# A change to a kernel

A Trainium2 kernel in raw Bass. Each change is traced through the code before it is run; then its result is given, and at the end why.

## The inputs

The reference program's inputs, by name, type and shape:

~~~text
x: float32 [16, 128, 512]
ctx_1024: float32 [16, 2048, 512]
L0_xattn_wq: float32 [512, 512]
L0_xattn_bq: float32 [512]
L0_xattn_wk: float32 [512, 512]
L0_xattn_bk: float32 [512]
L0_xattn_wv: float32 [512, 512]
L0_xattn_bv: float32 [512]
L0_xattn_wo: float32 [512, 512]
L0_xattn_bo: float32 [512]
L0_attn_in_proj_w: float32 [2048, 512]
L0_attn_conv_w: float32 [1024, 4]
L0_attn_conv_b: float32 [1024]
L0_attn_x_proj_w: float32 [64, 1024]
L0_attn_dt_proj_w: float32 [1024, 32]
L0_attn_dt_proj_b: float32 [1024]
L0_attn_A_log: float32 [1024, 16]
L0_attn_D: float32 [1024]
L0_attn_out_proj_w: float32 [512, 1024]
L0_attn_mlp_w1: float32 [2048, 512]
L0_attn_mlp_b1: float32 [2048]
L0_attn_mlp_w2: float32 [512, 2048]
L0_attn_mlp_b2: float32 [512]
L0_attn_norm1_w: float32 [512]
L0_ffn_cond: float32 [4, 2048, 256]
L0_ffn_mask: float32 [4, 2048]
L0_ffn_W_shared: float32 [512, 512]
L0_ffn_W_expert: float32 [512, 512]
L0_ffn_W_gate: float32 [512, 7]
L0_ffn_bias: float32 [512]
~~~

## The kernel

This version passes the check below. Parts that the changes do not touch are left out, as marked.

~~~python
from contextlib import ExitStack
import numpy as np
import concourse.bass as bass
from concourse import mybir
F32 = mybir.dt.float32
F32R = mybir.dt.float32r
ALU = mybir.AluOpType
ACT = mybir.ActivationFunctionType
AX = mybir.AxisListType
P = 128
LN_EPS = 1e-5
RMS_EPS = 1e-6
# ... lines 13 to 24 left out
def cross_attention(nc, x, wq_t, bq, ctx_t, wk_t, wv_t, bk, bv, bo, q_dram, attn_dram, x_dram, heads, semaphores):
# ... lines 26 to 43 left out
    group = 4
    q_steps = batches // group
    T = group * queries
    assert q_steps == 4 and x.shape == (batches, queries, width)
    with ExitStack() as ctx:
# ... lines 49 to 66 left out
        ident = sb("a_ident", [P, P])
# ... lines 68 to 84 left out
        xn = prob_sums[:]
# ... lines 86 to 109 left out
        xn_ready, turned = sem("q_xn_ready"), sem("q_turned")
# ... lines 111 to 126 left out
        def run_sync(sp):
# ... lines 128 to 138 left out
            for dst, src in ((bq_sb, bq), (bk_sb, bk), (bv_sb, bv)):
                sp.dma_start(dst[:], src).then_inc(bias_loaded, 16)
# ... lines 141 to 145 left out
            sp.wait_ge(xn_ready, 1)
# ... lines 147 to 150 left out
            sp.wait_ge(xn_ready, 2)
# ... lines 152 to 179 left out
            def store_last():
# ... lines 181 to 185 left out
            return store_last, wait_for_scores
        def run_gpsimd(pool):
            pool.memset(ident[:], 0.0).then_inc(ident_ready, 1)
# ... lines 189 to 199 left out
            def make_rstd(i):
                pool.wait_ge(moments_ready, i + 1)
                pool.tensor_tensor(rstd[:], moments[:, :, 1], eps[:], ALU.add).then_inc(rstd_ready, 1)
                pool.wait_ge(rstd_ready, i * 2 + 1)
                pool.tensor_tensor(rstd[:], rstd[:], minus_half[:], ALU.pow).then_inc(rstd_ready, 1)
            def add_bo(i):
                pool.wait_ge(x_tile_loaded, (i + 1) * 16)
                pool.tensor_tensor(x_tile, x_tile, bo_rows[:], ALU.add).then_inc(bo_added, 1)
# ... lines 208 to 222 left out
        def run_scalar(act):
# ... lines 224 to 244 left out
            def batch(i):
                for s in range(blocks):
# ... lines 247 to 251 left out
                    for r in range(per_block):
# ... lines 253 to 257 left out
                        act.copy(v_sb[:, s * per_block + r, :], value_bank(s, r)).then_inc(v_ready, 1)
                for t in range(tiles):
# ... lines 260 to 266 left out
                    if t == 0:
                        act.wait_ge(proj_ready, (i + 1) * blocks * 2 * chunks)
                        act.copy(v_sb[:, tiles - 1, :], value_bank(blocks - 1, per_block - 1)).then_inc(v_ready, 1)
            with act.Fori(0, batches) as i:
                batch(i)
        def run_vector(dve):
# ... lines 273 to 286 left out
            def normalise(i):
# ... lines 288 to 302 left out
                ins.then_inc(xn_ready, 1)
# ... lines 304 to 341 left out
            def divide(i, g):
# ... lines 343 to 351 left out
                dve.tensor_tensor(out_sb[:, g, :], out_sb[:, g, :], bv_sb[:, g:g + 1].to_broadcast([P, queries]),
                                  ALU.add).then_inc(attn_ready, 1)
            def add_up(i, u):
# ... lines 355 to 359 left out
                else:
                    dve.wait_ge(summed, i * sum_units + u - 2 + 1 + 4)
                    dve.tensor_tensor(part, part, probs[:, u % 4], ALU.add).then_inc(summed, 1)
# ... lines 363 to 397 left out
            def divide_last():
# ... lines 399 to 401 left out
        def run_tensor(pe):
            pe.sem_inc(pv_done, 2)
            pe.wait_ge(ident_ready, 6)
            def turn_queries(i):
                pe.wait_ge(xn_ready, i + 1)
# ... lines 407 to 439 left out
            def project(out, products, part=None):
                steps = [(lhs(k), rhs(k)) for lhs, rhs in products for k in range(chunks)]
# ... lines 442 to 488 left out
            def turn_neg_max(i):
                pe.wait_ge(pad_ready, i + 1)
                for g in range(chunks):
                    ins = pe.transpose(misc[:, g * P:(g + 1) * P],
                                       neg_max_pad[:, g * row_tiles:(g + 1) * row_tiles, :].rearrange(
                                           "p j d -> p (j d)"), ident[:])
                ins.then_inc(pad_turned, 1)
            def score_tile(i, t):
# ... lines 497 to 508 left out
                for g in range(chunks):
                    for n, (k_part, q_part) in enumerate(((k_hi, q_hi), (k_hi, q_lo), (k_lo, q_hi))):
                        for j in range(row_tiles):
                            last = g == chunks - 1 and n == 2
                            ins = pe.matmul(banks[j][:, g * queries:(g + 1) * queries], k_part[head_rows(j), g, ts],
                                            q_part[head_rows(j), g, :], start=False, stop=last,
                                            tile_position=(j * hd, 0))
                            if last and j == row_tiles - 1:
# ... lines 517 to 547 left out
            def batch(i, first, last):
# ... lines 549 to 568 left out
                if not last:
# ... lines 570 to 581 left out
        return run_sync, run_gpsimd, run_scalar, run_vector, run_tensor, attention_done
def mamba(nc, x, attn_dram, wo_t, w_in_t, conv_w, conv_b, w_x_t, w_dt_t, dt_b, a_log, d_skip,
# ... lines 584 to 589 left out
    chunks, inner_chunks = width // P, inner // P
    group = 2
    steps = batches // group
    T = group * seq
    pairs = inner_chunks // 2
# ... lines 595 to 598 left out
    half = inner_chunks // 2
    LAST_PAIR_AT = units - groups
    assert seq == P and inner_chunks == 2 * chunks == 8 and rows == 64 and pairs == 4 and taps == 4
    assert steps % 2 == 0 and rank % 32 == 0
# ... lines 603 to 606 left out
    POOL_LOW = (26, 31)
    POOL_DT_H0 = 30
    ACT_LOG1, ACT_SQUARES, ACT_XN, ACT_XN_T, ACT_SCALE, ACT_TAP, ACT_U = 1, 8, 6, 7, 13, (11, 12, 14, 16), 17
# ... lines 610 to 617 stand in the diff
    C_BEHIND = 2
    bc_dram = nc.dram_tensor("bc_scratch", (steps, 2 * states, T), F32).ap()
    with ExitStack() as ctx:
# ... lines 621 to 626 left out
        xn = sb("b_xn", [P, 2, group, width])
        conv_w_sb, conv_b_sb = sb("b_conv_w", [P, inner_chunks, taps]), sb("b_conv_b", [P, inner_chunks])
        a_neg, d_sb = sb("b_a", [P, inner_chunks, states]), sb("b_d", [P, inner_chunks])
        ident = sb("b_ident", [P, P])
# ... lines 631 to 639 left out
        w_x = sb("b_w_x", [P, inner_chunks, rows])
# ... lines 641 to 645 left out
        u = sb("b_u", [P, 2, inner_chunks, T])
        gate_even = sb("b_gate_even", [P, inner_chunks, T])
        dt = sb("b_dt", [P, 2, inner_chunks, T])
        dt_u = sb("b_dt_u", [P, inner_chunks, T])
# ... lines 650 to 652 left out
        mix = sb("b_mix", [P, group, width])
        norm_sb = sb("b_norm", [P, width])
        spare = sb("b_spare", [P, group * width])
        w_out = sb("b_w_out", [P, inner_chunks, width])
        gate = (gate_even, sb("b_gate_odd", [P, inner_chunks, T]))
        e_neg = (x1[:].rearrange("p b d -> p (b d)"), mix[:].rearrange("p b d -> p (b d)"))
# ... lines 659 to 661 left out
        work = psum("b_work", [P, 3, 512])
# ... lines 663 to 669 left out
        xn_ready, turned, xn_t_ready = sem("b_xn_ready"), sem("b_turned_ready"), sem("b_xn_t_ready")
# ... lines 671 to 680 left out
        dt_ready, dt_u_ready = sem("b_dt_ready"), sem("b_dt_u_ready")
# ... lines 682 to 687 left out
        out_ready, sum_ready = sem("b_out_ready"), sem("b_sum_ready")
        squared, weighted, zm_ready, zm_stored = (sem("b_squared"), sem("b_weighted"), sem("b_zm_ready"),
                                                  sem("b_zm_stored"))
# ... lines 691 to 703 left out
        def on_pool(i):
            return POOL_C_LAST if i == steps - 1 else POOL_C
# ... lines 706 to 711 left out
        def run_steps(eng, front, body, finish):
            front(0, 0)
            body(0, 0, True, False)
            for i in range(1, steps - 1):
                body(i, i % 2, False, False)
            body(steps - 1, 1, False, True)
            finish()
        def run_sync(sp, store_last, wait_for_scores, load_first):
            sp.sem_inc(zm_stored, 32)
# ... lines 721 to 735 left out
            for dst, src in ((w_x[:], w_x_t.rearrange("(k p) o -> p k o", p=P)),
                             (w_dt[0:rank, :], w_dt_t), (w_dt[rank:rank + 1, :], dt_b),
                             (a_neg[:], a_log), (d_sb[:], d_skip)):
                sp.dma_start(dst, src).then_inc(loaded, 16)
# ... lines 740 to 742 left out
            store_last()
            sp.dma_start(norm_sb[:], norm_w.partition_broadcast(P)).then_inc(out_loaded, 16)
            sp.dma_start(w_out[:], w_out_t.rearrange("(k p) o -> p k o", p=P)).then_inc(out_loaded, 16)
            def store_x1(j):
                sp.wait_ge(xn_ready, j + 1)
# ... lines 748 to 762 left out
            def body(i, par, first, last):
                j = i + 1
                if not last:
                    sp.wait_ge(dt_ready, i * 2 + 1)
# ... lines 767 to 773 left out
                if not last:
                    store_x1(j)
                else:
                    sp.wait_ge(dt_ready, i * 2 + 1)
                    sp.wait_ge(z_product, steps * pairs)
                    load_first(lambda unit: sp.wait_ge(scanned, i * units + unit + 1),
                               lambda unit: sp.wait_ge(summed, i * units + unit + 1 + 4))
                if not first:
                    sp.wait_ge(zm_ready, i)
                    sp.dma_start(zm_v[i - 1], mix[:]).then_inc(zm_stored, 16)
                if not last:
# ... lines 785 to 788 left out
            def finish():
                sp.wait_ge(summed, steps * units + 4)
            run_steps(sp, front, body, finish)
# ... lines 792 to 800 stand in the diff
            pool.wait_ge(ready, 1)
            pool.affine_select(out=ident[:], in_=ident[:], compare_op=ALU.not_equal, fill=1.0, base=0,
                               pattern=[[-1, P]], channel_multiplier=1).then_inc(ready, 1)
# ... lines 804 to 810 left out
            def make_rstd(n, out, variance, eps, done):
                pool.tensor_tensor(out[:], variance, eps[:], ALU.add).then_inc(done, 1)
# ... lines 813 to 821 left out
            def weigh_out(t):
# ... lines 823 to 825 left out
                pool.tensor_tensor(mix[:], mix[:], norm_sb[:].unsqueeze(1).to_broadcast([P, group, width]),
# ... lines 827 to 830 left out
            def make_dt(j, par, h):
                pool.wait_ge(log_ready, j * 2 + h + 1)
                pool.tensor_tensor(dt_half(par, h), dt_half(par, h), e_round[h], ALU.add).then_inc(log_added, 1)
                pool.wait_ge(log_added, j * 2 + h + 1)
                pool.tensor_tensor(dt_half(par, h), dt_half(par, h), e_neg[h], ALU.add).then_inc(dt_ready, 1)
# ... lines 836 to 840 left out
            def make_dt_u(j, par, p):
                pool.wait_ge(dt_ready, j * 2 + p // 2 + 1)
# ... lines 843 to 848 left out
            def body(i, par, first, last):
                j = i + 1
                for m in range(units):
# ... lines 852 to 873 left out
                    if not last:
# ... lines 875 to 881 left out
                    else:
                        in_last_step(m)
            run_steps(pool, front, body, lambda: None)
# ... lines 885 to 897 stand in the diff
                    act.activation(squares, mix[:, b, :], ACT.Square, scale=float(width) ** -0.5,
                                   accum_out=mean_sq[:, b:b + 1]).then_inc(squared, 1)
                    act.wait_ge(squared, t * group + b + 1)
            def scale_out(t):
                act.wait_ge(weighted, t + 1)
                for b in range(group):
                    ins = act.activation(mix[:, b, :], mix[:, b, :], ACT.Copy, scale=out_rstd[:, b:b + 1])
                ins.then_inc(zm_ready, 1)
            def layernorm(j, par):
                act.wait_ge(shift_ready, j * 2 + 2)
                if j >= 2:
                    act.wait_ge(sum_ready, (j - 1) * group)
                for b in range(group):
                    ins = act.activation(xn[:, par, b, :], x1[:, b, :], ACT.Identity, bias=shift_ln[:, b:b + 1],
                                         scale=rstd[:, b:b + 1])
                ins.then_inc(xn_ready, 1)
            def take_turned(j):
                for b in range(group):
                    act.wait_ge(turned, j * group + b + 1)
                    act.copy(xn_t[:, :, b * P:(b + 1) * P],
                             work[:, b, :].rearrange("p (k t) -> p k t", t=P)).then_inc(xn_t_ready, 1)
            def tap(j, par, n):
                act.wait_ge(x_product, j * pairs + n + 1)
                for cc in range(2):
                    c = 2 * n + cc
                    ins = act.activation(u[:, par, c, :], work[:, x_bank(n), cc * T:(cc + 1) * T], ACT.Identity,
# ... lines 924 to 931 left out
            def take_z(j, par, n):
                act.wait_ge(z_product, j * pairs + n + 1)
                act.copy(gate[par][:, 2 * n:2 * n + 2, :],
                         work[:, z_bank(n), :].rearrange("p (c t) -> p c t", t=T)).then_inc(z_taken, 1)
# ... lines 936 to 938 left out
            def take_dbc(j, first):
# ... lines 940 to 942 left out
                act.copy(dt_low[0:rank, :], work[0:rank, 0, 0:T])
                act.copy(bc_rows[rank:rows, :], work[rank:rows, 0, 0:T]).then_inc(dbc_ready, 1)
            def take_t(j, par, h):
# ... lines 946 to 948 left out
                else:
                    act.wait_ge(zm_stored, (j + 1) * 16)
                both = work[:, 0:2, :].rearrange("p r c -> p (r c)")
# ... lines 952 to 989 left out
            def body(i, par, first, last):
                j = i + 1
                for m in range(units):
# ... lines 993 to 1003 left out
                    if m % (units // 2) == 0:
                        act.wait_ge(dt_ready, i * 2 + p // 2 + 1)
                    slot = decay[:, m % 2].rearrange("p (q t) -> p q t", t=seq)
                    act.copy(slot[:, :, 0], zeros[:])
# ... lines 1008 to 1015 left out
                    if m == ACT_GATE:
                        silu_gate(i, par)
                    if first:
# ... lines 1019 to 1026 stand in the diff
                            scale_out(i - 1)
                    if last:
                        in_last_step(m)
# ... lines 1030 to 1045 left out
                        round_sum(j, ACT_ROUND.index(m))
                    if m == ACT_LOG0:
                        log(j, 0)
# ... lines 1049 to 1058 stand in the diff
            dve.sem_inc(y_ready, 1)
            dve.wait_ge(ready, 7)
            def add_heads(j, b, bank):
# ... lines 1062 to 1064 left out
                dve.tensor_tensor(x1[:, b, :], work[:, bank, :], x1[:, b, :], ALU.add).then_inc(x1_ready, 1)
# ... lines 1066 to 1069 left out
            def convolve(j, par, n):
                dve.wait_ge(tap_ready, j * pairs + n + 1)
                for shift in range(1, taps):
                    for cc in range(2):
                        c = 2 * n + cc
                        out = by_batch(u[:, par, c, :])[:, :, shift:]
                        src = by_batch(work[:, x_bank(n), cc * T:(cc + 1) * T])[:, :, 0:seq - shift]
                        ins = dve.scalar_tensor_tensor(out, src, conv_w_sb[:, c, taps - 1 - shift:taps - shift], out,
                                                       ALU.mult, ALU.add)
# ... lines 1079 to 1084 left out
            def first_dt(j, par):
                dve.wait_ge(log_ready, j * 2 + 1)
                dve.tensor_tensor(dt_half(par, 0), dt_half(par, 0), e_round[0], ALU.add).then_inc(log_added, 1)
                dve.wait_ge(log_added, j * 2 + 1)
                dve.tensor_tensor(dt_half(par, 0), dt_half(par, 0), e_neg[0], ALU.add).then_inc(dt_ready, 1)
                dve.wait_ge(dt_ready, j * 2 + 1)
# ... lines 1091 to 1093 left out
            def end_pair(i, par, p):
                dve.wait_ge(summed, i * units + (p + 1) * groups + 4)
                dve.wait_ge(gate_ready, i + 1)
# ... lines 1097 to 1102 stand in the diff
                    add_heads(j, b, 2 - b)
                divide_last()
                dve.wait_ge(x_half_loaded, X_HALF_LOADED)
# ... lines 1106 to 1113 left out
            def body(i, par, first, last):
                j = i + 1
                chain.base, chain.n = (i + 1) * FRONT_LINKS, 0
                for m in range(units):
# ... lines 1118 to 1122 left out
                    dve.tensor_tensor_scan(state, decay[:, m % 2], increments,
                                           0.0, ALU.mult, ALU.add).then_inc(scanned, 1)
# ... lines 1125 to 1129 left out
                    if m not in on_pool(i):
                        dve.wait_ge(scanned, i * units + m + 1)
                        if p == 0:
                            dve.wait_ge(bc_loaded[g], i * 32 + 32)
                        dve.tensor_tensor(drive[:, m % 4],
# ... lines 1135 to 1140 stand in the diff
                        add_heads(j, DVE_X1.index(m), 2)
                    if m in DVE_CONV:
                        convolve(j, 1 - par, DVE_CONV.index(m))
# ... lines 1144 to 1149 stand in the diff
            pe.wait_ge(wo_loaded, WO_LOADED)
            def project_heads(j, b, first):
                if b == 0:
# ... lines 1153 to 1157 left out
                for g in range(chunks):
                    ins = pe.matmul(work[:, 2 - b if first else 2, :], attn[:, b, g, :], wo[:, g, :], start=(g == 0),
                                    stop=(g == chunks - 1))
                ins.then_inc(o_ready, 1)
            def turn(j, par):
                pe.wait_ge(xn_ready, j + 1)
                if j >= 2:
                    pe.wait_ge(sum_ready, (j - 1) * group)
                for b in range(group):
                    for k in range(chunks):
                        ins = pe.transpose(work[:, b, k * P:(k + 1) * P], xn[:, par, b, k * P:(k + 1) * P], ident[:])
                    ins.then_inc(turned, 1)
            def project_in(bank, cc, col):
                for k in range(chunks):
                    ins = pe.matmul(work[:, bank, cc * T:(cc + 1) * T], w_in[:, k, col:col + P],
# ... lines 1173 to 1191 left out
            def project_x(j, par):
                pe.wait_ge(u_ready, j + 1)
                for c in range(inner_chunks):
                    ins = pe.matmul(work[0:rows, 0, 0:T], w_x[:, c], u[:, par, c, :],
                                    start=(c == 0), stop=(c == inner_chunks - 1))
                ins.then_inc(dbc_product, 1)
            def project_dt(j, h):
# ... lines 1199 to 1203 left out
                for c in range(half):
                    col = (h * half + c) * P
                    ins = pe.matmul(work[:, c // 2, (c % 2) * T:(c % 2 + 1) * T], w_dt[:, col:col + P],
                                    dt_low[:], start=True, stop=True)
                ins.then_inc(dt_product, 1)
            def project_out(i, par, p, last):
                pe.wait_ge(y_ready, i * pairs + p + 2)
# ... lines 1211 to 1223 stand in the diff
                for b in range(group):
                    project_heads(j, b, True)
                values_last()
# ... lines 1227 to 1241 left out
            def body(i, par, first, last):
                j = i + 1
                for m in range(units):
# ... lines 1245 to 1248 left out
                    for s in range(SG):
                        ins = pe.matmul(y_ps[:], ident[:], drive[:, m % 4, s].rearrange("p c t -> p (c t)"),
# ... lines 1251 to 1254 left out
                    if not last:
# ... lines 1256 to 1268 left out
                    if m in PE_OUT:
                        project_out(i, par, PE_OUT.index(m), last)
            run_steps(pe, front, body, lambda: None)
            def sum_added(eng):
                eng.wait_ge(sum_ready, steps * group)
            return lambda: project_out(steps - 1, 1, pairs - 1, True), sum_added
        return run_sync, run_gpsimd, run_scalar, run_vector, run_tensor
def feed_forward(nc, x1_dram, zm_dram, w1_t, b1, w2_t, b2, norm_w, w_gate, w_shared_t, w_expert_t, bias, out, semaphores):
    batches, _, width = x1_dram.shape
    hidden = w2_t.shape[0]
    gates = w_gate.shape[1]
    chunks, hidden_chunks = width // P, hidden // P
    group = 2
    steps = batches // group
    T = group * P
# ... lines 1284 to 1289 stand in the diff
    PE_TURN, PE_GATE, PE_SHARED, PE_EXPERT = 6, 8, (9, 12), (11, 13)
    ACT_SQUARES, ACT_XF, ACT_EXP, ACT_SCALE = 1, 7, 10, 2
    ACT_EXPERTS = (12, 13, 14, 15)
    ACT_HIGH, POOL_LOW, LATE = (8, 9, 10, 11, 12, 13, 14, 15), (14, 17, 20, 23), 25
    DVE_ADD, DVE_X2, DVE_XF, DVE_LOW, DVE_GATE, DVE_WEIGHTS, DVE_OUT = 0, 3, 5, 7, 9, 11, (11, 14)
    with ExitStack() as ctx:
# ... lines 1296 to 1301 left out
        mix = sb("c_mix", [P, group, width])
        b2_sb, norm_sb, bias_sb = sb("c_b2", [P, width]), sb("c_norm", [P, width]), sb("c_bias", [P, width])
        w_g, w_g_parts = sb("c_w_g", [P, chunks, gates]), sb("c_w_g_parts", [P, chunks, 2, 8], F32R)
# ... lines 1305 to 1312 left out
        with nc.sbuf_tensor("c_w1_raw", [P, chunks, hidden], F32) as w1_raw:
            pass
        w1_lo = sb("c_w1_lo", [P, chunks, hidden], F32R)
        ident = sb("c_ident", [P, P])
# ... lines 1317 to 1322 left out
        with nc.sbuf_tensor("c_w2_raw", [P, hidden_chunks, width], F32) as w2_raw:
# ... lines 1324 to 1326 left out
        with nc.sbuf_tensor("c_w_s_raw", [P, chunks, width], F32) as w_s_raw:
# ... lines 1328 to 1330 left out
        with nc.sbuf_tensor("c_w_e_raw", [P, chunks, width], F32) as w_e_raw:
            pass
        w_e_lo = sb("c_w_e_lo", [P, chunks, width], F32R)
        with nc.sbuf_tensor("c_squares", [P, width], F32) as squares_raw:
# ... lines 1335 to 1337 left out
        with nc.sbuf_tensor("c_h", [P, 4, T], F32) as h:
# ... lines 1339 to 1346 left out
        ring = psum("c_ring", [P, 2, 512])
# ... lines 1348 to 1351 left out
        consts_loaded, experts_loaded = sem("c_consts_loaded"), sem("c_experts_loaded")
# ... lines 1353 to 1371 left out
        def run_steps(eng, body):
            body(0, 0, True, False)
            for i in range(1, steps - 1):
                body(i, i % 2, False, False)
            body(steps - 1, 1, False, True)
# ... lines 1377 to 1397 left out
        def high_w1(act, m):
            if m in ACT_HIGH:
                n = ACT_HIGH.index(m)
                act.wait_ge(w1_loaded[n % 2], (n // 2 + 1) * 16)
                act.copy(w1_hi[:, :, piece_cols(n)], w1_raw[:, :, piece_cols(n)]).then_inc(w1_high, 1)
        def low_w1(pool, n):
            cols = piece_cols(n)
            pool.wait_ge(w1_high, n + 1)
            pool.tensor_tensor(w1_lo[:, :, cols], w1_raw[:, :, cols], w1_hi[:, :, cols].bitcast(F32),
                               ALU.subtract).then_inc(w1_split, 1)
# ... lines 1408 to 1429 stand in the diff
                if not last:
                    sp.wait_ge(mix_ready, i * group + group)
                    sp.dma_start(zm[:, 1 - par], zm_v[i + 1]).then_inc(zm_loaded, 16)
                sp.wait_ge(ffn_taken, i * group + 1)
                sp.dma_start(out_v[i - 1], out_sb[:]).then_inc(out_stored, 16)
                sp.wait_ge(out_stored, (i + 1) * 16)
                sp.dma_start(x1[:], x1_v[i]).then_inc(x1_loaded, 16)
            run_steps(sp, body)
            for b in range(group):
                sp.wait_ge(ffn_taken, (steps - 1) * group + b + 2)
                sp.dma_start(out_v[steps - 1, :, b], out_sb[:, b]).then_inc(out_stored, 16)
            sp.wait_ge(out_stored, 16 * (steps + group))
        CONSTS_LOADED, EXPERTS_LOADED = 3 * 16, 3 * 16
        def run_gpsimd(pool, weigh_last):
            pool.memset(ident[:], 0.0).then_inc(ready, 1)
# ... lines 1445 to 1449 left out
            pool.affine_select(out=ident[:], in_=ident[:], compare_op=ALU.not_equal, fill=1.0, base=0,
# ... lines 1451 to 1468 left out
            def low_gate():
                pool.wait_ge(w_g_split, 2)
                pool.tensor_tensor(w_g_parts[:, :, 1, 0:gates], w_g[:], w_g_parts[:, :, 0, 0:gates].bitcast(F32),
                                   ALU.subtract).then_inc(w_g_split, 1)
            def low_experts():
                for e, (raw, hi, lo) in enumerate(((w_s_raw, w_s_hi, w_s_lo), (w_e_raw, w_e_hi, w_e_lo))):
# ... lines 1475 to 1479 left out
            def make_rstd(n, out, variance, eps, done, at=slice(0, group)):
                pool.tensor_tensor(out[:, at], variance, eps[:, at], ALU.add).then_inc(done, 1)
# ... lines 1482 to 1491 left out
            def body(t, par, first, last):
                pool.wait_ge(consts_loaded, CONSTS_LOADED)
                pool.wait_ge(zm_turned, (t + 1) * group)
                pool.tensor_tensor(zm[:, par], zm[:, par], b2_sb[:].unsqueeze(1).to_broadcast([P, group, width]),
                                   ALU.add).then_inc(zm_biased, 1)
# ... lines 1497 to 1500 left out
                if last:
# ... lines 1502 to 1508 left out
        def run_scalar(act, take_last_squares, scale_last):
            act.sem_inc(h_ready, 2)
            def take_zm(i):
                for b in range(group):
                    act.wait_ge(zm_turned, i * group + b + 1)
                    act.copy(zm_hi[:, :, b * P:(b + 1) * P],
                             turned_ps[:, b, :].rearrange("p (k t) -> p k t", t=P)).then_inc(zm_hi_ready, 1)
            def take_squares(t):
                for b in range(group):
                    act.wait_ge(mix_ready, t * group + b + 1 + group)
                    act.activation(squares, mix[:, b, :], ACT.Square, scale=float(width) ** -0.5,
                                   accum_out=mean_sq[:, b:b + 1]).then_inc(squared, 1)
                    act.wait_ge(squared, t * group + b + 1)
            def take_xf(t):
                for b in range(group):
                    act.wait_ge(xf_turned, t * group + b + 1)
                    cols, turned = slice(b * P, (b + 1) * P), turned_ps[:, b, :].rearrange("p (k t) -> p k t", t=P)
                    act.copy(xf_hi[:, :, cols], turned).then_inc(xf_hi_ready, 1)
# ... lines 1527 to 1532 left out
            def high_w2(n):
                act.wait_ge(w2_loaded[n % 2], (n // 2 + 1) * 16)
                act.copy(w2_hi[:, piece_rows(n), :], w2_raw[:, piece_rows(n), :]).then_inc(w2_high_late, 1)
            def high_expert(n):
                act.wait_ge(experts_loaded, EXPERTS_LOADED)
                raw, hi = ((w_s_raw, w_s_hi), (w_e_raw, w_e_hi))[n // 2]
                ks = slice(n % 2 * 2, n % 2 * 2 + 2)
                act.copy(hi[:, ks, :], raw[:, ks, :]).then_inc(experts_high, 1)
            def high_gate():
                act.wait_ge(w_g_split, 1)
                act.copy(w_g_parts[:, :, 0, 0:gates], w_g[:]).then_inc(w_g_split, 1)
# ... lines 1544 to 1546 left out
            def body(i, par, first, last):
                for m in range(hidden_chunks):
# ... lines 1549 to 1562 left out
                    if m == ACT_SQUARES:
                        take_squares(i - 1)
# ... lines 1565 to 1568 left out
                if not last:
                    take_zm(i + 1)
            def tail(t):
                take_squares(t)
                take_xf(t)
                for b in range(group):
                    act.wait_ge(logits_ready, t + b + 1)
                    act.activation(exps[:, b, :], top[:, b, :], ACT.Exp, bias=neg_top[:, b:b + 1],
# ... lines 1577 to 1583 stand in the diff
            dve.sem_inc(ffn_taken, 1)
            dve.wait_ge(ready, 6)
            TAIL_LINKS = group + 11
# ... lines 1587 to 1603 left out
            def add_mlp(t, par):
# ... lines 1605 to 1607 left out
                for b in range(group):
                    dve.tensor_tensor(mix[:, b, :], acc[:, b, :], zm[:, par, b, :], ALU.add).then_inc(mix_ready, 1)
            def make_x2(t):
                dve.wait_ge(rms_ready, t * 2 + 2)
                for b in range(group):
                    ins = dve.scalar_tensor_tensor(mix[:, b, :], mix[:, b, :], rms_rstd[:, b:b + 1], norm_sb[:],
# ... lines 1614 to 1616 left out
                dve.tensor_tensor(mix[:], mix[:], x1[:], ALU.add).then_inc(x2_ready, 1)
                dve.wait_ge(x2_ready, t + 1)
                for b in range(group):
                    ins = dve.bn_stats(stats[:, b, :], mix[:, b, :])
# ... lines 1621 to 1625 left out
            def make_xf(t):
                dve.wait_ge(rstd_ready, t * 2 + 2)
                dve.wait_ge(out_stored, t * 16 + 16)
                for b in range(group):
                    ins = dve.tensor_scalar(xf[:, b, :], mix[:, b, :], moments[:, b, 0:1], rstd[:, b:b + 1],
# ... lines 1631 to 1633 left out
                chain(dve.tensor_tensor(mix[:], mix[:], bias_sb[:].unsqueeze(1).to_broadcast([P, group, width]),
                                        ALU.add))
# ... lines 1636 to 1640 left out
            def take_gate(t):
# ... lines 1642 to 1644 left out
                dve.tensor_tensor(logits[:, :, 0:gates], logits[:, :, 0:gates], parts[:, :, 1, 0:gates], ALU.add
# ... lines 1646 to 1652 left out
            def weigh(t):
# ... lines 1654 to 1657 left out
                chain(dve.tensor_reduce(two_sum[:], two[:], AX.X, ALU.add))
                chain(dve.reciprocal(two_sum[:], two_sum[:]))
                chain(dve.tensor_tensor(two[:], two[:], two_sum[:].unsqueeze(2).to_broadcast([P, group, 2]), ALU.mult))
                chain(dve.tensor_reduce(token_weight[:], two[:], AX.X, ALU.add))
            def finish(t, b):
                dve.wait_ge(ffn_ready, t * group + b + 1)
                chain(dve.scalar_tensor_tensor(out_sb[:, b, :], experts_ps[:, 1, :], token_weight[:, b:b + 1],
                                               mix[:, b, :], ALU.mult, ALU.add))
                dve.tensor_tensor(out_sb[:, b, :], out_sb[:, b, :], experts_ps[:, 0, :], ALU.add
# ... lines 1667 to 1672 stand in the diff
                    chain.base, chain.n = (i - 1) * TAIL_LINKS, 0
                for m in range(hidden_chunks):
                    split_h(i, m)
# ... lines 1676 to 1694 left out
                if not last:
                    split_zm(i + 1)
            def tail(t, par):
                ones = [slice(b, b + 1) for b in range(group)]
                def add(b):
# ... lines 1700 to 1702 left out
                    dve.tensor_tensor(mix[:, b, :], acc[:, b, :], zm[:, par, b, :], ALU.add).then_inc(mix_ready, 1)
                def sum_up(b):
                    dve.wait_ge(rms_ready, (t + b) * 2 + 2)
                    chain(dve.scalar_tensor_tensor(mix[:, b, :], mix[:, b, :], rms_rstd[:, b:b + 1], norm_sb[:],
                                                   ALU.mult, ALU.mult))
                    dve.wait_ge(x1_loaded, t * 16 + 16)
                    dve.tensor_tensor(mix[:, b, :], mix[:, b, :], x1[:, b, :], ALU.add).then_inc(x2_ready, 1)
                def measure(b):
                    dve.wait_ge(x2_ready, t + b + 1)
                    chain(dve.bn_stats(stats[:, b, :], mix[:, b, :]))
                    dve.memset(wait_taker[:], 0.0)
                    dve.bn_aggr(moments[:, b, :], stats[:, b, :]).then_inc(moments_ready, 1)
                def normalise(b):
                    dve.wait_ge(rstd_ready, (t + b) * 2 + 2)
                    dve.wait_ge(out_stored, t * 16 + 16)
                    dve.tensor_scalar(xf[:, b, :], mix[:, b, :], moments[:, b, 0:1], rstd[:, b:b + 1],
                                      ALU.subtract, ALU.mult).then_inc(xf_ready, 1)
                def add_bias(b):
                    dve.wait_ge(xf_ready, t + b + 1)
                    chain(dve.tensor_tensor(mix[:, b, :], mix[:, b, :], bias_sb[:], ALU.add))
                def choose(b):
# ... lines 1724 to 1726 left out
                    dve.tensor_tensor(logits[:, b, 0:gates], logits[:, b, 0:gates], parts[:, 1, 0:gates], ALU.add
# ... lines 1728 to 1732 left out
                def weigh_one(b):
# ... lines 1734 to 1737 left out
                    chain(dve.tensor_reduce(two_sum[:, ones[b]], two[:, b, :], AX.X, ALU.add))
                    chain(dve.reciprocal(two_sum[:, ones[b]], two_sum[:, ones[b]]))
                    chain(dve.tensor_tensor(two[:, b, :], two[:, b, :], two_sum[:, ones[b]].to_broadcast([P, 2]), ALU.mult))
                    chain(dve.tensor_reduce(token_weight[:, ones[b]], two[:, b, :], AX.X, ALU.add))
                def finish_one(b):
                    shared_ps, expert_ps = tail_banks(b)
                    dve.wait_ge(ffn_ready, t * group + 2 * b + 1)
                    chain(dve.scalar_tensor_tensor(out_sb[:, b, :], expert_ps, token_weight[:, b:b + 1], mix[:, b, :],
                                                   ALU.mult, ALU.add))
                    dve.wait_ge(ffn_ready, t * group + 2 * b + 2)
                    dve.tensor_tensor(out_sb[:, b, :], out_sb[:, b, :], shared_ps, ALU.add).then_inc(ffn_taken, 1)
                add(0)
                add(1)
# ... lines 1751 to 1765 left out
            chain.base, chain.n = (steps - 1) * TAIL_LINKS, 0
            tail(steps - 1, 1)
        def run_tensor(pe, project_last_out, sum_added):
            pe.sem_inc(h_used, 4)
            pe.wait_ge(ready, 6)
            def turn_zm(i, par, waits):
# ... lines 1772 to 1774 left out
                for b in range(group):
                    for k in range(chunks):
                        ins = pe.transpose(turned_ps[:, b, k * P:(k + 1) * P], zm[:, par, b, k * P:(k + 1) * P],
                                           ident[:])
# ... lines 1779 to 1805 left out
            def turn_xf(t):
                pe.wait_ge(xf_ready, t + 1)
                for b in range(group):
                    for k in range(chunks):
                        ins = pe.transpose(turned_ps[:, b, k * P:(k + 1) * P], xf[:, b, k * P:(k + 1) * P], ident[:])
# ... lines 1811 to 1840 left out
            def body(i, par, first, last):
# ... lines 1842 to 1855 left out
                if last:
# ... lines 1857 to 1860 left out
            def tail(t):
# ... lines 1862 to 1868 left out
                def turn_one(b):
                    pe.wait_ge(xf_ready, t + b + 1)
                    for k in range(chunks):
                        ins = pe.transpose(turned_ps[:, b, k * P:(k + 1) * P], xf[:, b, k * P:(k + 1) * P], ident[:])
# ... lines 1873 to 1883 left out
                def products(out, b, steps_of, first, last):
                    for n, (a, w) in enumerate(steps_of):
                        for k in range(chunks):
                            ins = pe.matmul(out, a[:, k, b * P:(b + 1) * P], w[:, k, :], start=(first and n == 0 and k == 0),
                                            stop=(last and n == len(steps_of) - 1 and k == chunks - 1))
# ... lines 1889 to 1910 left out
            tail(steps - 1)
        early = load_first, first_low_w1, high_w1
        return early, (run_sync, run_gpsimd, run_scalar, run_vector, run_tensor)
def perceiver_layer(nc, i, out):
# ... lines 1915 to 1917 left out
    x_dram = nc.dram_tensor("x_scratch", (batches, seq, width), F32).ap()
    attn_dram = nc.dram_tensor("attn_scratch", heads_shape, F32).ap()
    x1_dram = nc.dram_tensor("x1_scratch", (batches, seq, width), F32).ap()
    zm_dram = nc.dram_tensor("zm_scratch", (batches, seq, width), F32).ap()
    with ExitStack() as semaphores:
# ... lines 1923 to 1925 left out
        state_space = mamba(nc, x_dram, attn_dram, i["xattn_wo"], i["in_proj_w"], i["conv_w"], i["conv_b"],
                            i["x_proj_w"], i["dt_proj_w"], i["dt_proj_b"], i["A_log"], i["D"], i["out_proj_w"],
                            i["norm1_w"], x1_dram, zm_dram, semaphores)
        (load_first, first_low_w1, high_w1), mlp = feed_forward(
            nc, x1_dram, zm_dram, i["mlp_w1"], i["mlp_b1"], i["mlp_w2"], i["mlp_b2"], i["norm1_w"], i["W_gate"],
            i["W_shared"], i["W_expert"], i["bias"], out, semaphores)
        block = semaphores.enter_context(nc.Block())
# ... lines 1933 to 1941 stand in the diff
            weigh_last = state_space[1](pool, lambda m: first_low_w1(pool, m))
            mlp[1](pool, weigh_last)
        @block.scalar
        def _(act):
            attention[2](act)
            take_last_squares, scale_last = state_space[2](act, lambda m: high_w1(act, m), attention[5])
            mlp[2](act, take_last_squares, scale_last)
# ... lines 1949 to 1956 stand in the diff
            project_last_out, sum_added = state_space[4](pe, values_last)
            mlp[4](pe, project_last_out, sum_added)
def kernel(**inputs):
# ... lines 1960 to 1988 left out
~~~

## The check

Each version is built for the chip and then run in the instruction-level simulator with its race detector on. The run must end, and the outputs must be finite and agree with the reference within bounds. A version can fail by a data race, a semaphore race, a deadlock, NaN or inf, wrong values, a read of memory that it has not written, or a refusal by the build. The simulator fills memory that was never written with NaN and refuses most reads of bytes that still belong to an earlier tile.

## Change 1, to the kernel above

~~~diff
--- before.py
+++ after.py
@@ -610,8 +610,7 @@
     ACT_Z, ACT_DBC, ACT_ABS, ACT_EXP = (18, 20, 26, 29), 19, (22, 25), (23, 28)
     ACT_ROUND, ACT_LOG0, ACT_GATE = (24, 30), 27, 4
     ACT_FIRST_Z = (0, 1, 2)
-    DVE_X1, DVE_CONV = (2, 4), (11, 12, 13, 15)
-    ACT_TAKE_OUT = 6
+    DVE_SUM, DVE_X1, DVE_CONV = 5, (2, 4), (11, 12, 13, 15)
     Y_BEGIN = (2, 10, 18, 26)
     LATE_GROUPS = 3
     POOL_C, POOL_C_LAST = (10, 11, 12, 14, 17, 19), (9, 12, 26, 28)
@@ -792,9 +791,10 @@
             def store_last_zm():
                 sp.wait_ge(zm_ready, steps)
                 sp.dma_start(zm_v[steps - 1], mix[:]).then_inc(zm_stored, 16)
+            def wait_for_stores():
                 sp.wait_ge(x1_stored, 16 * steps)
                 sp.wait_ge(zm_stored, 16 * (steps + 2))
-            return store_last_zm
+            return store_last_zm, wait_for_stores
         WO_LOADED, X_HALF_LOADED, Z_HALF_LOADED, LOADED, OUT_LOADED = (16 * n for n in (2, 2 + chunks, chunks, 5, 2))
         def run_gpsimd(pool, in_last_step):
             pool.memset(ident[:], 0.0).then_inc(ready, 1)
@@ -885,13 +885,6 @@
             return lambda: weigh_out(steps - 1)
         def run_scalar(act, in_last_step, attention_done):
             act.wait_ge(ready, 7)
-            def take_out(t, last):
-                act.wait_ge(zm_stored, t * 16 + 32)
-                if not last:
-                    act.wait_ge(dt_ready, t * 2 + 4)
-                for b in range(group):
-                    act.wait_ge(out_ready, t * group + b + 1)
-                    act.copy(mix[:, b, :], work[:, b, :]).then_inc(sum_ready, 1)
             def take_squares(t):
                 for b in range(group):
                     act.wait_ge(sum_ready, t * group + b + 1)
@@ -1019,8 +1012,6 @@
                         if m in ACT_FIRST_Z:
                             take_z(i, par, 1 + ACT_FIRST_Z.index(m))
                     else:
-                        if m == ACT_TAKE_OUT:
-                            take_out(i - 1, False)
                         if m == ACT_SQUARES:
                             take_squares(i - 1)
                         if m == ACT_SCALE:
@@ -1049,10 +1040,7 @@
                     if m in ACT_Z:
                         take_z(j, 1 - par, ACT_Z.index(m))
             run_steps(act, front, body, lambda: None)
-            def take_last():
-                take_out(steps - 1, True)
-                take_squares(steps - 1)
-            return take_last, lambda: scale_out(steps - 1)
+            return lambda: take_squares(steps - 1), lambda: scale_out(steps - 1)
         FRONT_LINKS = group + pairs * (taps - 2)
         def run_vector(dve, divide_last):
             chain = Chain(dve, dve_order)
@@ -1097,6 +1085,14 @@
                 pair = slice(2 * p, 2 * p + 2)
                 dve.tensor_tensor(gate[par][:, pair, :], y_ps[:].rearrange("p (c t) -> p c t", t=T),
                                   gate[par][:, pair, :], ALU.mult).then_inc(y_ready, 1)
+            def add_input(t, par, last):
+                dve.wait_ge(zm_stored, t * 16 + 32)
+                dve.wait_ge(xn_ready, t + 1)
+                if not last:
+                    dve.wait_ge(dt_ready, t * 2 + 4)
+                for b in range(group):
+                    dve.wait_ge(out_ready, t * group + b + 1)
+                    dve.tensor_tensor(mix[:, b, :], work[:, b, :], xn[:, par, b, :], ALU.add).then_inc(sum_ready, 1)
             def front(j, par):
                 chain.base, chain.n = 0, 0
                 for b in range(group):
@@ -1135,6 +1131,8 @@
                                           decay[:, m % 2].rearrange("p (n c t) -> p n c t", c=2, t=T),
                                           bc[:, g, 1].unsqueeze(2).to_broadcast([P, SG, 2, T]),
                                           ALU.mult).then_inc(y_part, 1)
+                    if not first and m == DVE_SUM:
+                        add_input(i - 1, 1 - par, False)
                     if last:
                         continue
                     if m in DVE_X1:
@@ -1144,6 +1142,7 @@
                 if not last:
                     assert chain.n == FRONT_LINKS, chain.n
             run_steps(dve, front, body, lambda: end_pair(steps - 1, 1, pairs - 1))
+            return lambda: add_input(steps - 1, 1, True)
         def run_tensor(pe, values_last):
             pe.sem_inc(summed, 4)
             pe.wait_ge(ready, 7)
@@ -1211,13 +1210,10 @@
                 if p == 0:
                     pe.wait_ge(out_loaded, OUT_LOADED)
                     pe.wait_ge(t_taken, (i + (1 if last else 2)) * 2)
-                    pe.wait_ge(xn_ready, i + 1)
-                for b in range(group):
-                    if p == 0:
-                        pe.matmul(work[:, b, :], ident[:], xn[:, par, b, :], start=True, stop=False)
+                for b in range(group):
                     for c in (2 * p, 2 * p + 1):
                         ins = pe.matmul(work[:, b, :], gate[par][:, c, b * P:(b + 1) * P], w_out[:, c, :],
-                                        start=False, stop=(c == inner_chunks - 1))
+                                        start=(c == 0), stop=(c == inner_chunks - 1))
                     if p == pairs - 1:
                         ins.then_inc(out_ready, 1)
             def front(j, par):
@@ -1284,6 +1280,7 @@
     LOWEST = -3.4e38
     LAG = 3
     GATES_READY = 3
+    SP_STORE_ZM = 5
     piece = 2
     pieces = hidden_chunks // piece
     assert gates == 7 and steps % 2 == 0
@@ -1408,22 +1405,24 @@
         def first_low_w1(pool, m):
             if m in POOL_LOW:
                 low_w1(pool, POOL_LOW.index(m))
-        def run_sync(sp, store_last_zm):
+        def run_sync(sp, store_last_zm, wait_for_stores):
             sp.sem_inc(out_stored, 16)
             for n in range(2):
                 load_w2(sp, n)
             for n in range(2, pieces):
                 sp.wait_ge(w2_split, n - 1)
                 load_w2(sp, n)
-            store_last_zm()
+                if n == SP_STORE_ZM:
+                    store_last_zm()
+            wait_for_stores()
+            sp.dma_start(w_s_raw[:], w_shared_t.rearrange("(k p) o -> p k o", p=P)).then_inc(experts_loaded, 16)
+            for dst, src in ((w_g[:], w_gate.rearrange("(k p) o -> p k o", p=P)),
+                             (w_e_raw[:], w_expert_t.rearrange("(k p) o -> p k o", p=P))):
+                sp.dma_start(dst, src).then_inc(experts_loaded, 16)
             for dst, src in ((b2_sb[:], b2.partition_broadcast(P)), (norm_sb[:], norm_w.partition_broadcast(P)),
                              (bias_sb[:], bias.partition_broadcast(P))):
                 sp.dma_start(dst, src).then_inc(consts_loaded, 16)
-            sp.dma_start(w_s_raw[:], w_shared_t.rearrange("(k p) o -> p k o", p=P)).then_inc(experts_loaded, 16)
             sp.dma_start(x1[:], x1_v[0]).then_inc(x1_loaded, 16)
-            for dst, src in ((w_g[:], w_gate.rearrange("(k p) o -> p k o", p=P)),
-                             (w_e_raw[:], w_expert_t.rearrange("(k p) o -> p k o", p=P))):
-                sp.dma_start(dst, src).then_inc(experts_loaded, 16)
             def body(i, par, first, last):
                 if first:
                     return
@@ -1577,7 +1576,7 @@
                                    accum_out=exp_sum[:, b:b + 1]).then_inc(exp_ready, 1)
             run_steps(act, body)
             tail(steps - 1)
-        def run_vector(dve):
+        def run_vector(dve, add_last_input):
             chain = Chain(dve, dve_order)
             dve.sem_inc(h_lo_ready, 4)
             dve.sem_inc(mix_ready, group)
@@ -1667,6 +1666,7 @@
                                   ).then_inc(ffn_taken, 1)
             split_zm(0)
             high_w2(0)
+            add_last_input()
             high_w2(1)
             def body(i, par, first, last):
                 if not first:
@@ -1933,9 +1933,9 @@
         @block.sync
         def _(sp):
             store_last, wait_for_scores = attention[0](sp)
-            store_last_zm = state_space[0](sp, store_last, wait_for_scores,
+            store_last_zm, wait_for_stores = state_space[0](sp, store_last, wait_for_scores,
                                            lambda *waits: load_first(sp, *waits))
-            mlp[0](sp, store_last_zm)
+            mlp[0](sp, store_last_zm, wait_for_stores)
         @block.gpsimd
         def _(pool):
             attention[1](pool)
@@ -1949,8 +1949,8 @@
         @block.vector
         def _(dve):
             divide_last = attention[3](dve)
-            state_space[3](dve, divide_last)
-            mlp[3](dve)
+            add_last_input = state_space[3](dve, divide_last)
+            mlp[3](dve, add_last_input)
         @block.tensor
         def _(pe):
             values_last = attention[4](pe)
~~~

### Trace

1. The hunks, in order.
- Constants: `ACT_TAKE_OUT = 6` goes and `DVE_SUM = 5` comes.
- Sync, Mamba: `store_last_zm` is cut in two, and the waits on `x1_stored` and `zm_stored` move to `wait_for_stores`.
- Scalar: `take_out` (PSUM `work` banks 0 and 1 to `mix`, increments `sum_ready`) is removed, with both calls.
- Vector: `add_input` reads `work[:, b, :]` and `xn[:, par, b, :]`, writes `mix[:, b, :]` and increments `sum_ready`. It is called at m == 5 of each body but the first, and once more as a returned lambda.
- Tensor: the identity matmul of `xn` and its `xn_ready` wait leave `project_out`; `start=(c == 0)` now opens the group.
- Sync, MLP: the last `zm` store moves inside the w2 loop at n == 5, and the later loads are reordered.
- Vector, MLP: `add_last_input()` runs between `high_w2(0)` and `high_w2(1)`. The callers pass the new values.

2. Accumulation in `project_out`. For p=0, b=0 the columns are c=0 (start) and c=1; then b=1 does the same in the other bank. Middle trip p=1: c=2, 3, neither start nor stop. Last p=3: c=6, 7, with stop at 7 and `out_ready`. The Trainium skill's PSUM page says the first matmul must clear the written bits of its whole bank in the quadrants it writes. The two b groups occupy separate 2 KiB banks, so neither start clears the other. The sum now lacks xn, and `add_input` supplies it once. The arithmetic agrees.

3. Waits that left with `take_out`: `zm_stored >= t*16+32`, `dt_ready >= t*2+4` when not last, and `out_ready >= t*group+b+1`. All three reappear in `add_input`, with `xn_ready >= t+1` added. For t=0: `zm_stored` 32 is met by `sp.sem_inc(zm_stored, 32)`, `dt_ready` must be 4, `out_ready` 1 then 2. For t=1: 48 (zm 0 stored), `dt_ready` 6, `out_ready` 3 and 4.

4. Is `mix` free at that write? It is also `e_neg[1]`. The pool reads it in `make_dt` for step t+1, half 1, whose increment is number (t+1)*2+2 = 2t+4. That is exactly the awaited value. On the scalar side `take_t` waits for `(j + 1) * 16`, which for j = t+2 means stores 0 to t are done. The buffer changes hands in order.

5. Does the xn parity match? At body i the call is `add_input(i - 1, 1 - par, False)` with par = i%2, so 1-par = (i-1)%2. At the end it is (steps-1, 1), and steps is even. Overwriting: `layernorm(j)` writes `xn[:, j%2]` after `sum_ready >= (j-1)*group`, which covers t = 0 to j-2. For j=2 that is 2, both halves of t=0. The wait that once covered the copy out of PSUM now covers this read.

6. Are `work` banks 0 and 1 overwritten before they are read? `turn(j)` waits for `sum_ready >= (j-1)*group`, so t=j-2 has been read. In the last body there is no turn, so could `project_out(steps-1, p=0)` start too early? Its `t_taken` wait is already old. It also waits for `y_ready >= i*pairs + 2`, which counts the gate product of pair 0. `end_pair` waits for `summed >= i*units + groups + 4`, so every unit of that pair must be scanned, the later ones issued after m=5 on the vector engine. The skill describes VectorE's queue as strict FIFO, and these later scans pass through PE's sums before the product is made. The order holds through that chain, where formerly it ran through the scalar engine.

7. The removed `xn_ready` wait in `project_out`: the instruction no longer reads xn. `turn` and `add_input` wait for it themselves. Nothing printed depended on it otherwise.

8. Operands: `add_input` has one PSUM and one SBUF input with an fp32 SBUF output, and both sides are [P, width]. The skill allows at most one tensor input from PSUM on VectorE. While bank 0 is read, PE may write bank 1, a different bank. It needs no chain link, and `FRONT_LINKS` is unchanged.

9. Can m == 5 block itself? The vector engine stops there until `out_ready` for step i-1. That needs `project_out(i-1, ..., 3)`, which waits for `y_ready` (i-1)*4+5, the product of the previous step's pair 3. The calls of `end_pair` and of that last projection in body i are in lines left out; `Y_BEGIN` starting at 2 only suggests they come before 5. `dt_ready` 2(i-1)+4 = 2i+2 is the pool's half 1 for step i, which follows `log(i, 1)`; `ACT_LOG1` is 1, so it is likely early, but the call and the pool's position are not printed. The printed lines show no cycle here.

10. The scalar engine at m=6 runs `layernorm`, needing `sum_ready` i*group from m=5 on the vector engine. `add_input` needs `xn_ready` only to t+1 = i, already given. `take_squares` at 8 waits for the same sums. No loop.

11. The final call. The vector engine runs `split_zm(0)`, `high_w2(0)`, then `add_last_input()`. Suspicion: PE receives `sum_added`, which waits for steps*group; if it stood before `turn_zm(0)`, `split_zm(0)` would wait on an add that follows it. Where it is called is left out. The first PSUM tensor printed there is `ring` of two banks, and `work` is the first printed in Mamba, so an overlap of `ring` with `work` banks 0 and 1 is plausible, and `ring` would follow the split. The printed lines do not establish the cycle.

12. `xn[:, 1]` is now read late, after MLP loads have begun. MLP tensors may share its bytes. Loads after `wait_for_stores()` follow `zm_ready >= steps`, hence the add. The w2 pieces up to 5 and `load_first` come earlier; their addresses are not printed, so no overlap can be shown. This is the riskiest read.

13. Sync: n=5 waits for `w2_split` 4, loads, then stores the last zm after `zm_ready` steps. n=6 and beyond wait behind that. A cycle would need `scale_last` or `weigh_last` to follow piece 6; those places are left out, while `ACT_SCALE` is 2. `wait_for_stores` still waits for 16*(steps+2), which equals 32 preset plus steps stores. `consts_loaded` and `experts_loaded` still total three loads each.

14. Names: `run_vector` in Mamba returns a lambda, passed as `add_last_input`; the sync pair is unpacked and passed. `take_squares(steps - 1)` still waits for `sum_ready`. All resolve.

15. Weighing: the dependencies of the moved addition are all restated or carried by existing waits. The riskiest access is `xn[:, 1]` in the final `add_input`. `dve.wait_ge(xn_ready, t + 1)` closes its producer side and `sum_ready` its printed consumers, while memory reuse by the MLP stays unseen. The forecast is a pass, with the remaining doubt on a data race there or a hang at m=5.

Verdict before the run: it passes the check (chance of passing: 72 in 100).

### Result

The version passed the check. It also gave the right result on a Trainium2 chip.

## Why change 1 passed

A near version failed with a data race:

~~~text
RaceCondition: Single-core race (core 0)
READ(b_mix) without proper synchronization with prior op WRITE(c_w_s_raw) that updates c_experts_loaded to 16, but this READ only waited on c_experts_loaded >= 0. Both are SDMA packets (numbered per (queue, engine) ring, over the whole run, in the order their producers registered them): prior is packets on HWDGE queue of SP (qSPDynamicHW) engines 0,1,2,3,4,5,6,7,8,9,10,11,12,13,14,15 (#348 on engine 0); current is packets on HWDGE queue of SP (qSPDynamicHW) engines 0,1,2,3,4,5,6,7,8,9,10,11,12,13,14,15 (#351 on engine 0): same ring (engine 0), but no packet from #348 up to (not including) #351 [cut]
[cut]
~~~

From that version to this one:

~~~diff
--- before.py
+++ after.py
@@ -792,7 +792,8 @@
                 sp.wait_ge(zm_ready, steps)
                 sp.dma_start(zm_v[steps - 1], mix[:]).then_inc(zm_stored, 16)
+            def wait_for_stores():
                 sp.wait_ge(x1_stored, 16 * steps)
                 sp.wait_ge(zm_stored, 16 * (steps + 2))
-            return store_last_zm
+            return store_last_zm, wait_for_stores
         WO_LOADED, X_HALF_LOADED, Z_HALF_LOADED, LOADED, OUT_LOADED = (16 * n for n in (2, 2 + chunks, chunks, 5, 2))
         def run_gpsimd(pool, in_last_step):
@@ -1280,4 +1281,5 @@
     LAG = 3
     GATES_READY = 3
+    SP_STORE_ZM = 5
     piece = 2
     pieces = hidden_chunks // piece
@@ -1404,5 +1406,5 @@
             if m in POOL_LOW:
                 low_w1(pool, POOL_LOW.index(m))
-        def run_sync(sp, store_last_zm):
+        def run_sync(sp, store_last_zm, wait_for_stores):
             sp.sem_inc(out_stored, 16)
             for n in range(2):
@@ -1411,9 +1413,11 @@
                 sp.wait_ge(w2_split, n - 1)
                 load_w2(sp, n)
+                if n == SP_STORE_ZM:
+                    store_last_zm()
+            wait_for_stores()
             sp.dma_start(w_s_raw[:], w_shared_t.rearrange("(k p) o -> p k o", p=P)).then_inc(experts_loaded, 16)
             for dst, src in ((w_g[:], w_gate.rearrange("(k p) o -> p k o", p=P)),
                              (w_e_raw[:], w_expert_t.rearrange("(k p) o -> p k o", p=P))):
                 sp.dma_start(dst, src).then_inc(experts_loaded, 16)
-            store_last_zm()
             for dst, src in ((b2_sb[:], b2.partition_broadcast(P)), (norm_sb[:], norm_w.partition_broadcast(P)),
                              (bias_sb[:], bias.partition_broadcast(P))):
@@ -1930,7 +1934,7 @@
         def _(sp):
             store_last, wait_for_scores = attention[0](sp)
-            store_last_zm = state_space[0](sp, store_last, wait_for_scores,
+            store_last_zm, wait_for_stores = state_space[0](sp, store_last, wait_for_scores,
                                            lambda *waits: load_first(sp, *waits))
-            mlp[0](sp, store_last_zm)
+            mlp[0](sp, store_last_zm, wait_for_stores)
         @block.gpsimd
         def _(pool):
~~~

The easiest place to break was the Sync queue around the last `zm` store. That store reads `mix`, and `w_s_raw`, loaded by the MLP, is laid over bytes of `b_mix`, as the near version's message shows: READ(b_mix) against the prior WRITE(c_w_s_raw).

In the near version the three expert loads were issued first and `store_last_zm()` after them, with no wait on `experts_loaded` between. The message says so: the read "only waited on c_experts_loaded >= 0". The load could also overwrite `mix` before it was stored.

Here the store is issued inside the w2 loop, `if n == SP_STORE_ZM:`, after `sp.wait_ge(zm_ready, steps)`. Then `wait_for_stores()` holds the queue at `sp.wait_ge(zm_stored, 16 * (steps + 2))`: 32 preset plus 16 for each of the steps stores, so every store has landed. Only then comes `sp.dma_start(w_s_raw[:], ...)`. For a load and then a store that reads its bytes, as in the near version, the position in the queue alone would not suffice: the Trainium skill's DMA page says two DMAs through one engine are not ordered and the completion semaphore is what orders them. That rule and the message decide the case.

The moved addition keeps the old waits on `zm_stored`, `dt_ready` and `out_ready`.

The trace in hindsight. The forecast was right. Step 13 comes closest: it counts "32 preset plus steps stores", correctly 32 plus 16 per store, 16*(steps+2), but does not name `mix` under `w_s_raw`. Step 12 says loads after `wait_for_stores()` "follow `zm_ready >= steps`, hence the add"; true, yet it makes `xn[:, 1]` the riskiest read, while the near run failed on `mix`.

Step 6 holds: "every unit of that pair must be scanned, the later ones issued after m=5". A pair has `groups` units, whose value is not printed; `Y_BEGIN = (2, 10, 18, 26)`, spaced by 8, suggests eight, so the units at m=6 and m=7 of pair 0 come after m=5, and its product likely begins near unit 10.

Steps 9, 11 and 13 left doubts on left-out lines: a hang at m=5, `sum_added` before the split, the store at n=5. The pass settles these for the simulator; the chip run gave right values.

To carry over. When a DMA store is moved among loads on one queue, check whether a load's destination shares bytes with the store's source, and that such a load stands behind the store, most safely behind a wait on the store's completion semaphore.
